# A change to a kernel

A Trainium2 kernel in raw Bass. Each change is traced through the code before it is run; then its result is given, and at the end why.

## The inputs

From the reference program:

~~~python
kernel_name = 'mk_conv_preact_d4_conv_nchw64_r2_9d4c15'
~~~

The reference program's inputs, by name, type and shape:

~~~text
x: float32 [2, 32, 64, 64]
L0_conv_conv_w: float32 [32, 32, 3, 3]
L0_conv_off_w: float32 [18, 32, 3, 3]
L0_conv_off_b: float32 [18]
L0_conv_mask_w: float32 [9, 32, 3, 3]
L0_conv_mask_b: float32 [9]
L0_conv_gamma: float32 [32]
L0_conv_beta: float32 [32]
L1_conv_weight: float32 [32, 32, 1, 1]
L1_conv_alpha_x: float32 []
L1_conv_alpha_w: float32 []
L2_conv_offset_w: float32 [18, 32, 3, 3]
L2_conv_offset_b: float32 [18]
L2_conv_deform_w: float32 [32, 32, 3, 3]
L2_conv_deform_b: float32 [32]
L3_conv_w1: float32 [32, 32]
L3_conv_b1: float32 [32]
L3_conv_w2: float32 [32, 32]
L3_conv_b2: float32 [32]
L3_conv_w3: float32 [32, 32]
L3_conv_b3: float32 [32]
~~~

## The kernel

This version passes the check below. Parts that the changes do not touch are left out, as marked.

~~~python
import concourse.bass as bass
from concourse import mybir
from contextlib import ExitStack
F32 = mybir.dt.float32
BF16 = mybir.dt.bfloat16
I32 = mybir.dt.int32
U32 = mybir.dt.uint32
ALU = mybir.AluOpType
ACT = mybir.ActivationFunctionType
AXIS_X = mybir.AxisListType.X
B, C, H, W = 2, 32, 64, 64
N = H * W
TAPS = 9
P = 128
TILES = N // P
GRID = H + 1
QPIX = -(-GRID * GRID // P) * P
QTILES = QPIX // P
BLK = 512
NBLK = N // BLK
CORNERS = 4
OFFS = 3 * TAPS
BN_EPS = 1e-5
GN_EPS = 1e-5
POOL_CONSTS = 10 + 12
DEFORMS = 2
SPLITS = 3
PAIRS = TILES // 2
KEY_PAIRS = TILES // 2
FIRST_MERGED = 6
MERGED = (PAIRS - FIRST_MERGED) // 2
CHUNKS = [2] * 8 + [3] * 4 + [2] * 2 + [0] * 2
MERGED_CHUNKS = [2, 2, 3, 3, 1, 2, 3, 3, 1, 2, 3, 3, 2, 2, 0, 0]
SUM_AT = [1, 2, 3, 4, 5, 6, 7]
MERGED_SUM_AT = [2, 3, 6, 7, 10, 11, 14]
SCORES, SUMS, FREE, SAMPLES = 0, 4, 5, 7
def build(nc, x, off_w, off_b, conv_w, gamma, beta, l1_w, l1_ax, l1_aw, off2_w, off2_b, conv2_w, conv2_b,
          w12, b12, w3, b3, out):
    ctx = ExitStack()
    with ctx:
        def sb(name, shape, dt=F32):
            return ctx.enter_context(nc.sbuf_tensor(name, shape, dt))
        def sem(name):
            return ctx.enter_context(nc.semaphore(name))
        quad_table = [[nc.dram_tensor(f"quad_table_{d}_{b}", [QPIX, CORNERS * C], F32, kind="Internal").ap()
                       for b in range(B)] for d in range(DEFORMS)]
        xs = sb("x_state", [C, B, N])
        y_all = sb("y_or_attention", [P, B * N])
        ys = y_all[0:C, :].rearrange("p (b n) -> p b n", b=B)
        att = y_all[:, :].bitcast(BF16).rearrange("p (s n) -> p s n", s=4)
        qa, ka, qb, kb = (att[:, s, :] for s in range(4))
        quads = sb("quads", [P, B, QPIX])
        arena = sb("quad_rows_or_splits", [P, 6144])
        quad_rows = arena[:, 0:QTILES * P].rearrange("p (t e) -> p t e", t=QTILES)
        parts = arena[0:2 * C, :].bitcast(BF16).rearrange("p (s n) -> p s n", s=SPLITS)
        g2 = sb("normed", [2 * C, N])
        scratch = sb("scratch", [P, 4096])
        probs = sb("probs", [P, 2, 2 * BLK])
        gathered = sb("gathered", [P, 2, TAPS * CORNERS * C])
        weighted = sb("weighted", [P, CORNERS * TAPS * C])
        sampled = sb("sampled", [P, 2, TAPS * C])
        vals = sb("vals", [3 * C, 2, 3 * P])
        corner_w = sb("corner_w", [P, B * TILES, TAPS * CORNERS])
        index_f = sb("index_f", [P, B * TILES + 2, TAPS])
        index_u = sb("index_u", [P, 2, TAPS], U32)
        base = sb("base", [P, TILES, TAPS, 2])
        ident = sb("ident", [P, P])
        ident_h = sb("ident_h", [P, P], BF16)
# ... lines 69 to 87 left out
        psum = ctx.enter_context(nc.psum_tensor("psum", [P, 8, BLK], F32))
        def part(n, width, dt=F32):
            a = scratch[:, n:n + width]
            return a if dt == F32 else a.bitcast(dt)
        CO = TILES * TAPS * 2
        offs = part(0, TILES * OFFS)
        flat_offs = part(864, 2 * BLK).rearrange("p (h n) -> p h n", h=2)
        pos = part(864, CO)
# ... lines 96 to 104 left out
        pool_consts = sem("pool_consts"); ident_made = sem("ident_made"); bias_spread = sem("bias_spread")
# ... lines 106 to 109 left out
        rows_turned = sem("rows_turned"); rows_copied = sem("rows_copied")
        rows_stored = [[sem(f"rows_stored_{d}_{b}") for b in range(B)] for d in range(DEFORMS)]
        mask_ready = sem("mask_ready"); index_ready = sem("index_ready")
        gathers = [sem(f"gathers_{u}") for u in range(2)]
        tile_steps = sem("tile_steps"); samples = sem("samples_ready"); turned = sem("samples_turned")
        vals_ready = sem("vals_ready"); outs = sem("outs_done"); outs_read = sem("outs_read")
        bn_out = sem("bn_out")
# ... lines 117 to 127 left out
        SHIFTS = [(sy, sx, [(dy, dx) for dy in range(2) for dx in range(2)
                            if (dy == 1 or sy == 0) and (dx == 1 or sx == 0)]) for sy in range(2) for sx in range(2)]
        N_CONST = 16 * (9 * DEFORMS + 14)
        CHUNK_N = TILES // NBLK * NBLK
        NM_STEPS, SUM_STEPS = 5, 7
        def lin(n, scale=1, off=0):
            var, step, start = n
            if isinstance(var, int):
                return (var * step + start) * scale + off
            return var * (step * scale) + (start * scale + off)
        def wait(eng, semaphore, value):
            if not isinstance(value, int) or value > 0:
                eng.wait_ge(semaphore, value)
        def norm_at(stage, b):
            return [(0, 0), (0, 1), (0, B), (1, 0), (2, 0), (1, 1), (2, 1), (3, 0), (3, 1)].index((stage, b))
        def phase(d, b):
            return B * d + b
        def pair_of(i, step=1, start=0):
            return (i, step, start)
        def tile_no(d, b, pair, u):
            var, step, start = pair
            return (var, 2 * step, 2 * start + TILES * phase(d, b) + u)
        def merged_pair(j, t):
            var, step, start = j
            return (var, 2 * step, 2 * start + FIRST_MERGED + t // 2), t % 2
        def quad_write(op, q, d, b, on_scalar=False):
            dy, dx = q // 2, q % 2
            dst = quads[C * q:C * q + C, b, 0:GRID * GRID].rearrange("p (y x) -> p y x", x=GRID)
            dst = dst[:, 1 - dy:1 - dy + H, 1 - dx:1 - dx + W]
            src = xs[:, b, :].rearrange("p (y x) -> p y x", x=W)
            n = norm_at(2 * d, b)
            if on_scalar:
                return op(dst, src, ACT.Identity, scale=norm[:, n, 0:1], bias=norm[:, n, 1:2])
            return op(dst, src, norm[:, n, 0:1], norm[:, n, 1:2], ALU.mult, ALU.add)
        def signs(b):
            return y_all[C * 2:C * 3, b * N:(b + 1) * N]
        @block.sync
        def _(sp):
            for b in range(B):
                sp.dma_start(xs[:, b, :], x[b].rearrange("c h w -> c (h w)")).then_inc(x_loaded[b], 16)
            sp.wait_ge(pool_consts, 2)
            for d, w in enumerate((off_w, off2_w)):
                for s, (sy, sx, cover) in enumerate(SHIFTS):
                    for dy, dx in cover:
                        q = 2 * dy + dx
                        sp.dma_start(off_w_sb[d][C * q:C * q + C, s, 0:OFFS - TAPS * d],
                                     w[sy + dy, sx + dx]).then_inc(consts_loaded, 16)
            sp.dma_start(off_b_row[:, 0, :], off_b).then_inc(consts_loaded, 16)
            sp.dma_start(off_b_row[:, 1, 0:2 * TAPS], off2_b).then_inc(consts_loaded, 16)
            for d, w in enumerate((conv_w, conv2_w)):
                sp.dma_start(conv_w_sb[d][:, :, :], w.rearrange("g p o -> p g o")).then_inc(consts_loaded, 16)
            for j, v in enumerate((gamma, beta, conv2_b)):
                sp.dma_start(col[:, j:j + 1], v).then_inc(consts_loaded, 16)
            for j, v in enumerate((l1_ax, l1_aw)):
                sp.dma_start(alpha[:, j:j + 1], v.to_broadcast([C, 1])).then_inc(consts_loaded, 16)
            sp.dma_start(l1_tmp[:, 0, :], l1_w).then_inc(consts_loaded, 16)
            sp.dma_start(w12_sb[0:C, :], w12).then_inc(consts_loaded, 16)
            sp.dma_start(w12_sb[C:C + 1, :], b12).then_inc(consts_loaded, 16)
            sp.dma_start(w3_sb[0:C, 0:C], w3).then_inc(consts_loaded, 16)
            sp.dma_start(w3_sb[C:C + 1, 0:C], b3).then_inc(consts_loaded, 16)
            for d in range(DEFORMS):
                for b in range(B):
                    for g0, g1 in ((0, 3), (3, 6), (6, 9)):
                        t0, t1 = 4 * g0, min(4 * g1, QTILES)
                        sp.wait_ge(rows_copied, 9 * phase(d, b) + g1)
                        sp.dma_start(quad_table[d][b].rearrange("(t p) e -> p t e", p=P)[:, t0:t1, :],
                                     quad_rows[:, t0:t1, :]).then_inc(rows_stored[d][b], 16)
            for b in range(B):
                sp.wait_ge(f_parts, b + 1)
                if b:
                    sp.wait_ge(summed, KEY_PAIRS * NBLK * b)
                hi, mid, lo = (parts[:, s, :] for s in range(SPLITS))
                for dst, at, src in ((qa, 0, hi), (qa, 1, hi), (qa, 2, mid), (qa, 3, mid), (qb, 0, hi), (qb, 1, lo)):
                    sp.dma_start(dst[C * at:C * at + C, :], src[0:C, :]).then_inc(spread[b], 16)
                for dst, at, src in ((ka, 0, hi), (ka, 1, mid), (ka, 2, hi), (ka, 3, mid), (kb, 0, lo), (kb, 1, hi)):
                    sp.dma_start(dst[C * at:C * at + C, :], src[C:2 * C, :]).then_inc(spread[b], 16)
                sp.wait_ge(x_final, NBLK * (b + 1))
                sp.dma_start(out[b].rearrange("c h w -> c (h w)"), xs[:, b, :]).then_inc(out_stored, 16)
            sp.wait_ge(out_stored, 16 * B)
        @block.gpsimd
        def _(pool):
            made = [0]
            def const(ins):
                made[0] += 1
                ins.then_inc(pool_consts, 1)
                pool.wait_ge(pool_consts, made[0])
            for d in range(DEFORMS):
                const(pool.memset(off_w_sb[d][:, :, :], 0.0))
            for b in range(B):
                const(pool.memset(quads[:, b, :], 0.0))
            const(pool.memset(eps[:, :], GN_EPS))
            const(pool.memset(ident[:, :], 0.0))
            pool.affine_select(out=ident[:, :], in_=ident[:, :], compare_op=ALU.not_equal, fill=1.0, base=0,
                               pattern=[[-1, P]], channel_multiplier=1).then_inc(ident_made, 1)
            pool.wait_ge(ident_made, 1)
            pool.tensor_copy(ident_h[:, :], ident[:, :]).then_inc(ident_made, 1)
            pool.wait_ge(ident_made, 2)
            const(pool.memset(ones[:, :], 1.0))
            const(pool.memset(w3_sb[0:C, C:2 * C], 0.0))
            const(pool.memset(w3_sb[C:C + 1, C:2 * C], 1.0))
            const(pool.memset(index_f[:, :, :], 0.0))
            for h in range(2):
                rows = slice(64 * h, 64 * h + 64)
                for ky in range(3):
                    const(pool.iota(base[rows, :, 3 * ky:3 * ky + 3, 0], [[2, TILES], [0, 3]], base=h + ky,
                                    channel_multiplier=0, allow_small_or_imprecise_dtypes=True))
                    const(pool.iota(base[rows, :, 3 * ky:3 * ky + 3, 1], [[0, TILES], [1, 3]], base=0,
                                    channel_multiplier=1, allow_small_or_imprecise_dtypes=True))
            assert made[0] == POOL_CONSTS
            for d in range(DEFORMS):
                pool.wait_ge(norm_ready, norm_at(2 * d, 0) + 1)
                quad_write(pool.tensor_scalar, 3, d, 0).then_inc(quads_ready, 1)
                def gather(b, u):
                    for k in range(TAPS):
                        pool.indirect_dma_start(
                            out=gathered[:, u, k * CORNERS * C:(k + 1) * CORNERS * C], out_offset=None,
                            in_=quad_table[d][b],
                            in_offset=bass.IndirectOffsetOnAxis(ap=index_u[:, u, k:k + 1], axis=0),
                        ).then_inc(gathers[u], 16)
                for b in range(B):
                    pool.wait_ge(rows_stored[d][b], 48)
                    if b == 0:
                        pool.wait_ge(index_ready, d + 1)
                        gather(b, 0)
                        gather(b, 1)
                    with pool.Fori(1 if b == 0 else 0, PAIRS) as i:
                        for u in range(2):
                            pool.wait_ge(samples, lin(tile_no(d, b, pair_of(i), u), 1, -1))
                            pool.nop(nofuse=True)
                            gather(b, u)
        @block.vector
        def _(v):
            count = [0]
            def step(ins):
                count[0] += 1
                ins.then_inc(dve, 1)
                v.wait_ge(dve, count[0])
            def normalise(n, tensor, gammas=None):
                for j, piece in enumerate(tensor):
                    last = v.bn_stats(stats[:, j, :], piece)
# ... lines 268 to 281 left out
            def pieces(t, b):
                return [t[:, b, BLK * j:BLK * j + BLK] for j in range(NBLK)]
            def two_quads(d, b):
                normalise(norm_at(2 * d, b), pieces(xs, b))
                for q in range(2):
                    quad_write(v.tensor_scalar, q, d, b).then_inc(quads_ready, 1)
            def offsets_of(d):
                width = OFFS - TAPS * d
                return offs[:, 0:TILES * width].rearrange("p (t c) -> p t c", c=width), width
            def corners(d, b):
                o, width = offsets_of(d)
                for h in range(2):
                    v.wait_ge(convs_turned, 2 * phase(d, b) + h + 1)
                    for g in range(4):
                        t = 16 * h + 4 * g
                        last = v.tensor_tensor(
                            o[:, t:t + 4, :],
                            psum[:, FREE + h, :].rearrange("p (t g c) -> p g t c", g=4, c=C)[:, g, :, 0:width],
                            off_b_all[:, d, None, 0:width].to_broadcast([P, 4, width]), ALU.add)
                last.then_inc(offs_ready, 1)
                v.wait_ge(offs_ready, phase(d, b) + 1)
                p4 = pos.rearrange("p (t k) -> p t k", t=TILES)
                step(v.tensor_tensor(p4, o[:, :, 0:2 * TAPS], base[:, :, :, :].rearrange("p t k c -> p t (k c)"), ALU.add))
                step(v.tensor_scalar(pos, pos, 0.0, float(H + 1), ALU.max, ALU.min))
                step(v.tensor_copy(floor_i, pos))
                step(v.tensor_copy(floor_f, floor_i))
                step(v.tensor_tensor(above, floor_f, pos, ALU.is_gt))
                step(v.tensor_tensor(floor_f, floor_f, above, ALU.subtract))
                step(v.tensor_scalar(floor_f, floor_f, float(H), None, ALU.min))
            def indices(d, b):
                o, width = offsets_of(d)
                fr = frac[:, :, :, :, :].rearrange("p t k c w -> p (t k c) w")
                step(v.tensor_tensor(fr[:, :, 1], pos, floor_f, ALU.subtract))
                step(v.tensor_scalar(fr[:, :, 0], fr[:, :, 1], -1.0, 1.0, ALU.mult, ALU.add))
                tk = frac[:, :, :, :, :].rearrange("p t k c w -> p (t k) c w")
                if d == 0:
                    v.wait_ge(mask_ready, b + 1)
                    step(v.tensor_tensor(frac[:, :, :, 0, :], frac[:, :, :, 0, :],
                                         o[:, :, 2 * TAPS:, None].to_broadcast([P, TILES, TAPS, 2]), ALU.mult))
                mine = slice(TILES * b, TILES * b + TILES)
                cw = corner_w[:, mine, :].rearrange("p t (k y x) -> p (t k) y x", k=TAPS, y=2)
                for dx in range(2):
                    v.tensor_tensor(cw[:, :, :, dx], tk[:, :, 0, :],
                                    tk[:, :, 1, dx:dx + 1].to_broadcast([P, TILES * TAPS, 2]),
                                    ALU.mult)
                ff = floor_f.rearrange("p (t k c) -> p t k c", t=TILES, c=2)
                v.scalar_tensor_tensor(index_f[:, mine, :], ff[:, :, :, 0], float(GRID), ff[:, :, :, 1],
                                       ALU.mult, ALU.add).then_inc(indexed, 1)
                v.wait_ge(indexed, phase(d, b) + 1)
                if b == 0:
                    v.tensor_copy(index_u[:, :, :], index_f[:, 0:2, :]).then_inc(index_ready, 1)
            def weight_corners(d, b, pair, u):
                n = tile_no(d, b, pair, u)
                var, stp, start = pair
                v.wait_ge(gathers[u], lin((var, stp, start + PAIRS * phase(d, b)), 16 * TAPS, 16 * TAPS))
                nxt = lin((var, 2 * stp, 2 * start + TILES * b + u + 2))
                own = lin((var, 2 * stp, 2 * start + TILES * b + u))
                if isinstance(nxt, int):
                    rows, cols = slice(nxt, nxt + 1), slice(own, own + 1)
                else:
                    rows, cols = bass.ds(nxt, 1), bass.ds(own, 1)
                v.tensor_copy(index_u[:, u, :], index_f[:, rows, :].rearrange("p a k -> p (a k)"))
                wait(v, samples, lin(n))
                v.tensor_tensor(
                    weighted[:, :].rearrange("p (q k c) -> p k q c", q=CORNERS, c=C),
                    gathered[:, u, :].rearrange("p (k q c) -> p k q c", k=TAPS, q=CORNERS),
                    corner_w[:, cols, :].rearrange("p a (k q) -> p (a k) q", q=CORNERS)
                    [:, :, :, None].to_broadcast([P, TAPS, CORNERS, C]), ALU.mult).then_inc(tile_steps, 1)
            def sum_corners(d, b, pair, u):
                n = tile_no(d, b, pair, u)
                v.wait_ge(tile_steps, lin(n, 2, 1))
                half = 2 * TAPS * C
                v.tensor_tensor(weighted[:, 0:half], weighted[:, 0:half], weighted[:, half:2 * half], ALU.add)\
                    .then_inc(tile_steps, 1)
                v.wait_ge(tile_steps, lin(n, 2, 2))
                wait(v, turned, lin(n, 1, -1))
                v.tensor_tensor(sampled[:, u, :], weighted[:, 0:half // 2], weighted[:, half // 2:half], ALU.add)\
                    .then_inc(samples, 1)
            def finish(pair, u):
                v.wait_ge(outs, lin(tile_no(1, 1, pair, u), 1, 1))
                var, stp, start = pair
                at = lin((var, 2 * stp, 2 * start + u), P)
                here = slice(at, at + P) if isinstance(at, int) else bass.ds(at, P)
                v.scalar_tensor_tensor(xs[:, 1, here], psum[0:C, SAMPLES, 3 * P:4 * P], col[:, 2:3], xs[:, 1, here],
                                       ALU.add, ALU.add).then_inc(outs_read, 1)
            def do_pair(d, b, pair):
                for u in range(2):
                    weight_corners(d, b, pair, u)
                    sum_corners(d, b, pair, u)
                    if (d, b) == (1, 1):
                        finish(pair, u)
            def pairs(d, b, beside):
                for i in range(len(beside)):
                    do_pair(d, b, pair_of(i))
                    for work in beside[i]:
                        work()
                if (d, b) != (1, 1):
                    with v.Fori(len(beside), PAIRS) as i:
                        do_pair(d, b, pair_of(i))
# ... lines 381 to 509 left out
            v.wait_ge(x_loaded[0], 16)
            v.wait_ge(pool_consts, POOL_CONSTS)
            two_quads(0, 0)
            corners(0, 0)
            indices(0, 0)
            v.wait_ge(x_loaded[1], 16)
            pairs(0, 0, [[lambda: two_quads(0, 1)], [], [], [lambda: corners(0, 1)], [lambda: indices(0, 1)]])
            pairs(0, 1, [])
            v.wait_ge(outs_read, TILES * B)
            normalise(norm_at(0, B), pieces(ys, 0) + pieces(ys, 1), (col[:, 0:1], col[:, 1:2]))
            v.wait_ge(l1w_tanh, 1)
# ... lines 521 to 547 left out
            attention(1)
        @block.scalar
        def _(act):
            act.wait_ge(pool_consts, 5)
            def deviation(n):
                act.wait_ge(var_ready, n + 1)
                act.activation(mv[:, n, 2:3], mv[:, n, 1:2], ACT.Sqrt, bias=eps[:, :]).then_inc(dev_ready, 1)
            def other_quads(d, b):
                n = norm_at(2 * d, b)
                deviation(n)
                act.wait_ge(norm_ready, n + 1)
                for q in (2, 3) if b else (2,):
                    quad_write(act.activation, q, d, b, on_scalar=True).then_inc(quads_ready, 1)
            def copy_offsets(d, b):
                ph = phase(d, b)
                wait(act, indexed, ph)
                for h in range(2):
                    act.wait_ge(convs, 2 * ph + h + 1)
                    act.activation(flat_offs[:, h, :], psum[:, FREE + h, :], ACT.Identity).then_inc(convs_copied, 1)
            def masks(b):
                act.wait_ge(offs_ready, b + 1)
                o = offs[:, 0:TILES * OFFS].rearrange("p (t c) -> p t c", c=OFFS)[:, :, 2 * TAPS:]
                act.activation(o, o, ACT.Sigmoid).then_inc(mask_ready, 1)
            def rows(d, b):
                ph = phase(d, b)
                if ph:
                    act.wait_ge(rows_stored[(ph - 1) // B][(ph - 1) % B], 48)
                for g in range(9):
                    act.wait_ge(rows_turned, 9 * ph + g + 1)
                    m = min(4, QTILES - 4 * g)
                    act.activation(quad_rows[:, 4 * g:4 * g + m, :].rearrange("p t e -> p (t e)"),
                                   psum[:, SCORES + (9 * ph + g) % 2, 0:m * P], ACT.Identity).then_inc(rows_copied, 1)
            def tile(d, b, pair, u):
                n = tile_no(d, b, pair, u)
                act.wait_ge(turned, lin(n, 1, 1))
                act.activation(vals[:, u, :], psum[0:3 * C, SAMPLES, 0:3 * P], ACT.Identity).then_inc(vals_ready, 1)
            def finish(d, b, pair, u):
                n = tile_no(d, b, pair, u)
                act.wait_ge(outs, lin(n, 1, 1))
                var, stp, start = pair
                at = lin((var, 2 * stp, 2 * start + u), P)
                here = slice(at, at + P) if isinstance(at, int) else bass.ds(at, P)
                bias = {} if d == 0 else {"bias": col[:, 2:3]}
                act.activation(ys[:, b, here], psum[0:C, SAMPLES, 3 * P:4 * P], ACT.Identity, **bias)\
                    .then_inc(outs_read, 1)
            def do_pair(d, b, pair):
                for u in range(2):
                    tile(d, b, pair, u)
                    if (d, b) != (1, 1):
                        finish(d, b, pair, u)
            def pairs(d, b, beside):
                for i in range(len(beside)):
                    do_pair(d, b, pair_of(i))
                    for work in beside[i]:
                        work()
                if (d, b) != (1, 1):
                    act.preload_act_table(ACT.Identity)
                    with act.Fori(len(beside), PAIRS) as i:
                        do_pair(d, b, pair_of(i))
            def l1_tanh_and_sign(b):
                act.wait_ge(l1_g, b + 1)
                if b:
                    act.wait_ge(l1_signs, b)
# ... lines 611 to 653 left out
            copy_offsets(0, 0)
            masks(0)
            rows(0, 0)
            pairs(0, 0, [[lambda: other_quads(0, 1)], [lambda: copy_offsets(0, 1)], [], [lambda: masks(1), lambda: rows(0, 1)], []])
            pairs(0, 1, [])
            n = norm_at(0, B)
            deviation(n)
            act.activation(l1_tmp[:, 1, :], l1_tmp[:, 0, :], ACT.Tanh, scale=alpha[:, 1:2])
# ... lines 662 to 679 left out
        def _(pe):
            pe.wait_ge(consts_loaded, N_CONST)
            pe.wait_ge(pool_consts, POOL_CONSTS)
            pe.wait_ge(ident_made, 2)
            pe.matmul(psum[:, SAMPLES, 0:OFFS + 2 * TAPS], ones[0:1, :],
                      off_b_row[:, :, :].rearrange("p d c -> p (d c)")[:, 0:OFFS + 2 * TAPS],
                      start=True, stop=True).then_inc(bias_spread, 1)
            def offsets(d, b):
                ph = phase(d, b)
                pe.wait_ge(quads_ready, 4 * (ph + 1))
                wait(pe, offs_ready, ph)
                grid = quads[:, b, 0:GRID * GRID].rearrange("p (y x) -> p y x", x=GRID)
                for h in range(2):
                    for s, (sy, sx, _) in enumerate(SHIFTS):
                        for g in range(4):
                            y = 8 * (4 * h + g) + sy
                            last = pe.matmul(psum[C * g:C * g + C, FREE + h, :].rearrange("p (y x) -> p y x", x=W),
                                             off_w_sb[d][:, s, :], grid[:, y:y + 8, sx:sx + W],
                                             start=s == 0, stop=s == 3)
                    last.then_inc(convs, 1)
            def turn_offsets(d, b):
                for h in range(2):
                    pe.wait_ge(convs_copied, 2 * phase(d, b) + h + 1)
                    for t in range(4):
                        last = pe.transpose(psum[:, FREE + h, P * t:P * t + P], flat_offs[:, h, P * t:P * t + P],
                                            ident[:, :])
                    last.then_inc(convs_turned, 1)
            def rows(d, b):
                ph = phase(d, b)
                for g in range(9):
                    wait(pe, rows_copied, 9 * ph + g - 1)
                    for t in range(4 * g, min(4 * g + 4, QTILES)):
                        last = pe.transpose(psum[:, SCORES + (9 * ph + g) % 2, P * (t - 4 * g):P * (t - 4 * g) + P],
                                            quads[:, b, P * t:P * t + P], ident[:, :])
                    last.then_inc(rows_turned, 1)
            def turn(d, b, pair, u):
                n = tile_no(d, b, pair, u)
                pe.wait_ge(samples, lin(n, 1, 1))
# ... lines 718 to 729 left out
            def do_pair(d, b, pair):
                for u in range(2):
                    turn(d, b, pair, u)
                    convolve(d, b, pair, u)
            def pairs(d, b, beside):
                for i in range(len(beside)):
                    do_pair(d, b, pair_of(i))
                    for work in beside[i]:
                        work()
                if (d, b) != (1, 1):
                    with pe.Fori(len(beside), PAIRS) as i:
                        do_pair(d, b, pair_of(i))
# ... lines 742 to 837 left out
            offsets(0, 0)
            turn_offsets(0, 0)
            rows(0, 0)
            pairs(0, 0, [[], [lambda: offsets(0, 1)], [lambda: turn_offsets(0, 1)], [lambda: rows(0, 1)], []])
            pairs(0, 1, [])
            l1_products(0)
            offsets(1, 0)
# ... lines 845 to 848 left out
            pairs(1, 1, [[], [lambda: l3_projections(0)], [lambda: l3_values(0)],
                         [lambda: pe.wait_ge(f3_ready, 4), lambda: pe.wait_ge(spread[0], 16 * 12),
                          lambda: score_chunks(0, first, range(CHUNK_N // 2))],
                         [lambda: score_chunks(0, first, range(CHUNK_N // 2, CHUNK_N))],
# ... lines 853 to 861 left out
def kernel(**inputs):
# ... lines 863 to 884 left out
    for name, v in arrays.items():
        v = np.ascontiguousarray(v)
        fed[f"in_{name}"] = v
        args.append(nc.dram_tensor(f"in_{name}", v.shape, mybir.dt.from_np(v.dtype), kind="ExternalInput").ap())
    args.append(nc.dram_tensor("out_x", (B, C, H, W), F32, kind="ExternalOutput").ap())
# ... lines 890 to 893 left out
~~~

## The check

Each version is built for the chip and then run in the instruction-level simulator with its race detector on. The run must end, and the outputs must be finite and agree with the reference within bounds. A version can fail by a data race, a semaphore race, a deadlock, NaN or inf, wrong values, a read of memory that it has not written, or a refusal by the build. The simulator fills memory that was never written with NaN and refuses most reads of bytes that still belong to an earlier tile.

## Change 1, to the kernel above

~~~diff
--- before.py
+++ after.py
@@ -14,15 +14,21 @@
 P = 128
 TILES = N // P
 GRID = H + 1
-QPIX = -(-GRID * GRID // P) * P
+PITCH = W + 2
+QPIX = -(-GRID * PITCH // P) * P
 QTILES = QPIX // P
 BLK = 512
 NBLK = N // BLK
 CORNERS = 4
+GROUPS = TILES // 4
+WINDOW = 5
+NEAR = 3
+LEAD = 2 * PITCH + 4
+TAIL = 4
 OFFS = 3 * TAPS
 BN_EPS = 1e-5
 GN_EPS = 1e-5
-POOL_CONSTS = 10 + 12
+POOL_CONSTS = 11 + 12
 DEFORMS = 2
 SPLITS = 3
 PAIRS = TILES // 2
@@ -44,6 +50,8 @@
             return ctx.enter_context(nc.semaphore(name))
         quad_table = [[nc.dram_tensor(f"quad_table_{d}_{b}", [QPIX, CORNERS * C], F32, kind="Internal").ap()
                        for b in range(B)] for d in range(DEFORMS)]
+        padded = [nc.dram_tensor(f"padded_image_{b}", [LEAD + QPIX + TAIL, C], F32, kind="Internal").ap()
+                  for b in range(B)]
         xs = sb("x_state", [C, B, N])
         y_all = sb("y_or_attention", [P, B * N])
         ys = y_all[0:C, :].rearrange("p (b n) -> p b n", b=B)
@@ -52,17 +60,26 @@
         quads = sb("quads", [P, B, QPIX])
         arena = sb("quad_rows_or_splits", [P, 6144])
         quad_rows = arena[:, 0:QTILES * P].rearrange("p (t e) -> p t e", t=QTILES)
+        windows = arena[:, QTILES * P:QTILES * P + 2 * WINDOW * WINDOW * C].rearrange(
+            "p (u y e) -> p u y e", u=2, y=WINDOW)
         parts = arena[0:2 * C, :].bitcast(BF16).rearrange("p (s n) -> p s n", s=SPLITS)
         g2 = sb("normed", [2 * C, N])
         scratch = sb("scratch", [P, 4096])
-        probs = sb("probs", [P, 2, 2 * BLK])
+        work = sb("probs_or_products", [P, 4 * BLK + CORNERS * TAPS * C])
+        probs = work[:, 0:4 * BLK].rearrange("p (u n) -> p u n", u=2)
+        weighted = work[:, 4 * BLK:4 * BLK + CORNERS * TAPS * C]
+        products = work[:, 0:NEAR * NEAR * TAPS * C]
         gathered = sb("gathered", [P, 2, TAPS * CORNERS * C])
-        weighted = sb("weighted", [P, CORNERS * TAPS * C])
+        hats = sb("hats", [P, B * GROUPS * 2, 2, TAPS, NEAR])
+        near_w = sb("near_w", [P, TAPS, NEAR * NEAR])
+        reach = sb("reach", [P, 4])
+        in_reach = sb("in_reach", [1, B], U32)
+        zeros = sb("zeros", [P, LEAD * C // P])
         sampled = sb("sampled", [P, 2, TAPS * C])
         vals = sb("vals", [3 * C, 2, 3 * P])
         corner_w = sb("corner_w", [P, B * TILES, TAPS * CORNERS])
         index_f = sb("index_f", [P, B * TILES + 2, TAPS])
-        index_u = sb("index_u", [P, 2, TAPS], U32)
+        index_u = sb("index_u", [P, 4, TAPS], U32)
         base = sb("base", [P, TILES, TAPS, 2])
         ident = sb("ident", [P, P])
         ident_h = sb("ident_h", [P, P], BF16)
@@ -110,6 +127,11 @@
         rows_turned = sem("rows_turned"); rows_copied = sem("rows_copied")
         rows_stored = [[sem(f"rows_stored_{d}_{b}") for b in range(B)] for d in range(DEFORMS)]
         mask_ready = sem("mask_ready"); index_ready = sem("index_ready")
+        padded_stored = [sem(f"padded_stored_{b}") for b in range(B)]
+        window_loads = [sem(f"window_loads_{u}") for u in range(2)]
+        far_gathers = [[sem(f"far_gathers_{b}_{u}") for u in range(2)] for b in range(B)]
+        reach_ready = sem("reach_ready"); reach_turned = sem("reach_turned"); reach_known = sem("reach_known")
+        near_steps = sem("near_steps")
         gathers = [sem(f"gathers_{u}") for u in range(2)]
         tile_steps = sem("tile_steps"); samples = sem("samples_ready"); turned = sem("samples_turned")
         vals_ready = sem("vals_ready"); outs = sem("outs_done"); outs_read = sem("outs_read")
@@ -147,12 +169,17 @@
         def tile_no(d, b, pair, u):
             var, step, start = pair
             return (var, 2 * step, 2 * start + TILES * phase(d, b) + u)
+        def window_tile(b, group, slot, u):
+            var, step, start = group
+            return (var, 4 * step, 4 * start + TILES * b + 2 * slot + u)
+        def rows_at(value, size=1):
+            return slice(value, value + size) if isinstance(value, int) else bass.ds(value, size)
         def merged_pair(j, t):
             var, step, start = j
             return (var, 2 * step, 2 * start + FIRST_MERGED + t // 2), t % 2
         def quad_write(op, q, d, b, on_scalar=False):
             dy, dx = q // 2, q % 2
-            dst = quads[C * q:C * q + C, b, 0:GRID * GRID].rearrange("p (y x) -> p y x", x=GRID)
+            dst = quads[C * q:C * q + C, b, 0:GRID * PITCH].rearrange("p (y x) -> p y x", x=PITCH)
             dst = dst[:, 1 - dy:1 - dy + H, 1 - dx:1 - dx + W]
             src = xs[:, b, :].rearrange("p (y x) -> p y x", x=W)
             n = norm_at(2 * d, b)
@@ -185,6 +212,11 @@
             sp.dma_start(w12_sb[C:C + 1, :], b12).then_inc(consts_loaded, 16)
             sp.dma_start(w3_sb[0:C, 0:C], w3).then_inc(consts_loaded, 16)
             sp.dma_start(w3_sb[C:C + 1, 0:C], b3).then_inc(consts_loaded, 16)
+            for b in range(B):
+                sp.dma_start(padded[b][0:LEAD, :].rearrange("r c -> (r c)").rearrange("(p n) -> p n", p=P),
+                             zeros[:, :]).then_inc(padded_stored[b], 16)
+                sp.dma_start(padded[b][LEAD + QPIX:LEAD + QPIX + TAIL, :].rearrange("r c -> (r c)")
+                             .rearrange("(p n) -> p n", p=P), zeros[:, 0:1]).then_inc(padded_stored[b], 16)
             for d in range(DEFORMS):
                 for b in range(B):
                     for g0, g1 in ((0, 3), (3, 6), (6, 9)):
@@ -192,6 +224,9 @@
                         sp.wait_ge(rows_copied, 9 * phase(d, b) + g1)
                         sp.dma_start(quad_table[d][b].rearrange("(t p) e -> p t e", p=P)[:, t0:t1, :],
                                      quad_rows[:, t0:t1, :]).then_inc(rows_stored[d][b], 16)
+                        if d == 0:
+                            sp.dma_start(padded[b][LEAD + P * t0:LEAD + P * t1, :].rearrange("(t p) c -> p t c", p=P),
+                                         quad_rows[:, t0:t1, 3 * C:4 * C]).then_inc(padded_stored[b], 16)
             for b in range(B):
                 sp.wait_ge(f_parts, b + 1)
                 if b:
@@ -226,6 +261,7 @@
             const(pool.memset(w3_sb[0:C, C:2 * C], 0.0))
             const(pool.memset(w3_sb[C:C + 1, C:2 * C], 1.0))
             const(pool.memset(index_f[:, :, :], 0.0))
+            const(pool.memset(zeros[:, :], 0.0))
             for h in range(2):
                 rows = slice(64 * h, 64 * h + 64)
                 for ky in range(3):
@@ -237,24 +273,52 @@
             for d in range(DEFORMS):
                 pool.wait_ge(norm_ready, norm_at(2 * d, 0) + 1)
                 quad_write(pool.tensor_scalar, 3, d, 0).then_inc(quads_ready, 1)
-                def gather(b, u):
+                def gather(b, u, rows, done):
                     for k in range(TAPS):
                         pool.indirect_dma_start(
                             out=gathered[:, u, k * CORNERS * C:(k + 1) * CORNERS * C], out_offset=None,
                             in_=quad_table[d][b],
-                            in_offset=bass.IndirectOffsetOnAxis(ap=index_u[:, u, k:k + 1], axis=0),
-                        ).then_inc(gathers[u], 16)
+                            in_offset=bass.IndirectOffsetOnAxis(ap=index_u[:, rows, k:k + 1], axis=0),
+                        ).then_inc(done, 16)
+                def await_samples(n):
+                    pool.wait_ge(samples, lin(n, 1, 1))
+                    pool.nop(nofuse=True)
+                def windowed_pair(b, group, near):
+                    with pool.If(near == 0):
+                        for u in range(2):
+                            await_samples(window_tile(b, group, 0, u))
+                            gather(b, u, 2 + u, far_gathers[b][u])
+                def gathered_pair(b, group, near):
+                    var, step, start = group
+                    last = (var, step, start - 1)
+                    for u in range(2):
+                        if b == 0 or not isinstance(var, int):
+                            await_samples(window_tile(b, last, 0, u))
+                            with pool.If(near == 0):
+                                await_samples(window_tile(b, last, 1, u))
+                        else:
+                            await_samples(window_tile(b, last, 1, u))
+                        gather(b, u, u, gathers[u])
                 for b in range(B):
                     pool.wait_ge(rows_stored[d][b], 48)
                     if b == 0:
                         pool.wait_ge(index_ready, d + 1)
-                        gather(b, 0)
-                        gather(b, 1)
-                    with pool.Fori(1 if b == 0 else 0, PAIRS) as i:
                         for u in range(2):
-                            pool.wait_ge(samples, lin(tile_no(d, b, pair_of(i), u), 1, -1))
-                            pool.nop(nofuse=True)
-                            gather(b, u)
+                            gather(b, u, u, gathers[u])
+                    if d == 0:
+                        pool.wait_ge(reach_known, b + 1)
+                        near = pool.value_load(in_reach[0:1, b:b + 1], min_val=0, max_val=1)
+                        if b:
+                            gathered_pair(b, (0, 0, 0), near)
+                        windowed_pair(b, (0, 0, 0), near)
+                        with pool.Fori(1, GROUPS) as i:
+                            gathered_pair(b, (i, 1, 0), near)
+                            windowed_pair(b, (i, 1, 0), near)
+                    else:
+                        with pool.Fori(1 if b == 0 else 0, PAIRS) as i:
+                            for u in range(2):
+                                await_samples((i, 2, TILES * phase(d, b) + u - 2))
+                                gather(b, u, u, gathers[u])
         @block.vector
         def _(v):
             count = [0]
@@ -325,30 +389,47 @@
                                     tk[:, :, 1, dx:dx + 1].to_broadcast([P, TILES * TAPS, 2]),
                                     ALU.mult)
                 ff = floor_f.rearrange("p (t k c) -> p t k c", t=TILES, c=2)
-                v.scalar_tensor_tensor(index_f[:, mine, :], ff[:, :, :, 0], float(GRID), ff[:, :, :, 1],
+                v.scalar_tensor_tensor(index_f[:, mine, :], ff[:, :, :, 0], float(PITCH), ff[:, :, :, 1],
                                        ALU.mult, ALU.add).then_inc(indexed, 1)
                 v.wait_ge(indexed, phase(d, b) + 1)
                 if b == 0:
-                    v.tensor_copy(index_u[:, :, :], index_f[:, 0:2, :]).then_inc(index_ready, 1)
-            def weight_corners(d, b, pair, u):
-                n = tile_no(d, b, pair, u)
-                var, stp, start = pair
-                v.wait_ge(gathers[u], lin((var, stp, start + PAIRS * phase(d, b)), 16 * TAPS, 16 * TAPS))
-                nxt = lin((var, 2 * stp, 2 * start + TILES * b + u + 2))
-                own = lin((var, 2 * stp, 2 * start + TILES * b + u))
-                if isinstance(nxt, int):
-                    rows, cols = slice(nxt, nxt + 1), slice(own, own + 1)
-                else:
-                    rows, cols = bass.ds(nxt, 1), bass.ds(own, 1)
-                v.tensor_copy(index_u[:, u, :], index_f[:, rows, :].rearrange("p a k -> p (a k)"))
+                    v.tensor_copy(index_u[:, 0:2, :], index_f[:, 0:2, :]).then_inc(index_ready, 1)
+            def hat_weights(b):
+                delta = part(864 + CO, CO)
+                step(v.tensor_tensor(delta, pos, base[:, :, :, :].rearrange("p t k c -> p (t k c)"), ALU.subtract))
+                mine = hats[:, 2 * GROUPS * b:2 * GROUPS * (b + 1)]
+                by_tile = mine.rearrange("p (g f) c k j -> p g f (c k) j", f=2)
+                for f in range(2):
+                    for c in range(2):
+                        src = delta.rearrange("p (g f k c) -> p g f k c", g=GROUPS, f=4, c=2)[:, :, 2 + f, :, c]
+                        v.tensor_scalar(by_tile[:, :, f, TAPS * c:TAPS * c + TAPS, 0], src, -1.0, 0.0, ALU.mult, ALU.max)
+                        last = v.tensor_scalar(by_tile[:, :, f, TAPS * c:TAPS * c + TAPS, 2], src, 0.0, None, ALU.max)
+                step(last)
+                flat = mine.rearrange("p t c k j -> p j (t c k)")
+                step(v.tensor_tensor(flat[:, 1, :], flat[:, 0, :], flat[:, 2, :], ALU.add))
+                v.reduce_max(reach[:, b:b + 1], flat[:, 1, :], AXIS_X).then_inc(reach_ready, 1)
+                v.wait_ge(reach_ready, b + 1)
+                step(v.tensor_scalar(flat[:, 1, :], flat[:, 1, :], -1.0, 1.0, ALU.mult, ALU.add))
+                o, _ = offsets_of(0)
+                m = o.rearrange("p (g f) c -> p g f c", f=4)
+                for f in range(2):
+                    rows_w = by_tile[:, :, f, 0:TAPS, :]
+                    last = v.tensor_tensor(rows_w, rows_w, m[:, :, 2 + f, 2 * TAPS:, None]
+                                           .to_broadcast([P, GROUPS, TAPS, NEAR]), ALU.mult)
+                step(last)
+                v.wait_ge(reach_turned, b + 1)
+                step(v.reduce_max(reach[0:1, 2 + b:3 + b], psum[0:1, FREE, 0:P], AXIS_X))
+                v.tensor_scalar(in_reach[:, b:b + 1], reach[0:1, 2 + b:3 + b], 1.0, None, ALU.is_lt)\
+                    .then_inc(reach_known, 1)
+                v.wait_ge(reach_known, b + 1)
+            def corner_products(n, cols, u):
                 wait(v, samples, lin(n))
                 v.tensor_tensor(
                     weighted[:, :].rearrange("p (q k c) -> p k q c", q=CORNERS, c=C),
                     gathered[:, u, :].rearrange("p (k q c) -> p k q c", k=TAPS, q=CORNERS),
-                    corner_w[:, cols, :].rearrange("p a (k q) -> p (a k) q", q=CORNERS)
+                    corner_w[:, rows_at(cols), :].rearrange("p a (k q) -> p (a k) q", q=CORNERS)
                     [:, :, :, None].to_broadcast([P, TAPS, CORNERS, C]), ALU.mult).then_inc(tile_steps, 1)
-            def sum_corners(d, b, pair, u):
-                n = tile_no(d, b, pair, u)
+            def corner_sums(n, u):
                 v.wait_ge(tile_steps, lin(n, 2, 1))
                 half = 2 * TAPS * C
                 v.tensor_tensor(weighted[:, 0:half], weighted[:, 0:half], weighted[:, half:2 * half], ALU.add)\
@@ -357,6 +438,53 @@
                 wait(v, turned, lin(n, 1, -1))
                 v.tensor_tensor(sampled[:, u, :], weighted[:, 0:half // 2], weighted[:, half // 2:half], ALU.add)\
                     .then_inc(samples, 1)
+            def weight_corners(d, b, pair, u):
+                var, stp, start = pair
+                v.wait_ge(gathers[u], lin((var, stp, start + GROUPS * B + PAIRS * b), 16 * TAPS, 16 * TAPS))
+                own = lin((var, 2 * stp, 2 * start + TILES * b + u))
+                v.tensor_copy(index_u[:, u, :], index_f[:, rows_at(own + 2), :].rearrange("p a k -> p (a k)"))
+                corner_products(tile_no(d, b, pair, u), own, u)
+            def sum_corners(d, b, pair, u):
+                corner_sums(tile_no(d, b, pair, u), u)
+            def gathered_tile(b, group, u):
+                n = window_tile(b, group, 0, u)
+                var, stp, start = group
+                v.wait_ge(gathers[u], lin((var, stp, start + GROUPS * b), 16 * TAPS, 16 * TAPS))
+                for rows, ahead in ((u, 4), (2 + u, 2)):
+                    v.tensor_copy(index_u[:, rows, :],
+                                  index_f[:, rows_at(lin(n, 1, ahead)), :].rearrange("p a k -> p (a k)"))
+                corner_products(n, lin(n), u)
+                corner_sums(n, u)
+            def windowed_tile(b, group, u, near):
+                n = window_tile(b, group, 1, u)
+                var, stp, start = group
+                v.wait_ge(window_loads[u], lin((var, stp, start + GROUPS * b), 32, 32))
+                with v.If(near == 1):
+                    h = hats[:, rows_at(lin((var, 2 * stp, 2 * start + 2 * GROUPS * b + u))), :, :, :]\
+                        .rearrange("p t c k j -> p (t c) k j")
+                    v.wait_ge(samples, lin(n))
+                    v.tensor_tensor(near_w[:, :, :].rearrange("p k (y x) -> p k y x", y=NEAR),
+                                    h[:, 0, :, :, None].to_broadcast([P, TAPS, NEAR, NEAR]),
+                                    h[:, 1, :, None, :].to_broadcast([P, TAPS, NEAR, NEAR]), ALU.mult)\
+                        .then_inc(tile_steps, 1)
+                    v.wait_ge(tile_steps, lin(n, 2, 1))
+                    win = windows[:, u, :, :].rearrange("p y (x c) -> p y x c", c=C)
+                    out9 = products.rearrange("p (d ky kx c) -> p d ky kx c", d=NEAR * NEAR, ky=3, c=C)
+                    w9 = near_w[:, :, :].rearrange("p (ky kx) d -> p d ky kx", ky=3)
+                    for dy in range(NEAR):
+                        for dx in range(NEAR):
+                            d9 = NEAR * dy + dx
+                            last = v.tensor_tensor(out9[:, d9], win[:, dy:dy + 3, dx:dx + 3, :],
+                                                   w9[:, d9, :, :, None].to_broadcast([P, 3, 3, C]), ALU.mult)
+                    last.then_inc(tile_steps, 1)
+                    v.wait_ge(tile_steps, lin(n, 2, 2))
+                    wait(v, turned, lin(n, 1, -1))
+                    v.reduce_sum(sampled[:, u, :], products.rearrange("p (d n) -> p n d", d=NEAR * NEAR), AXIS_X)\
+                        .then_inc(samples, 1)
+                with v.If(near == 0):
+                    v.wait_ge(far_gathers[b][u], lin(group, 16 * TAPS, 16 * TAPS))
+                    corner_products(n, lin(n), u)
+                    corner_sums(n, u)
             def finish(pair, u):
                 v.wait_ge(outs, lin(tile_no(1, 1, pair, u), 1, 1))
                 var, stp, start = pair
@@ -370,6 +498,23 @@
                     sum_corners(d, b, pair, u)
                     if (d, b) == (1, 1):
                         finish(pair, u)
+            def grouped_pairs(b, beside):
+                near = v.value_load(in_reach[0:1, b:b + 1], min_val=0, max_val=1) if b == 0 else None
+                for i in range(len(beside)):
+                    for u in range(2):
+                        if i % 2:
+                            windowed_tile(b, (0, 0, i // 2), u, near)
+                        else:
+                            gathered_tile(b, (0, 0, i // 2), u)
+                    for job in beside[i]:
+                        job()
+                if b:
+                    near = v.value_load(in_reach[0:1, b:b + 1], min_val=0, max_val=1)
+                with v.Fori(len(beside) // 2, GROUPS) as i:
+                    for u in range(2):
+                        gathered_tile(b, (i, 1, 0), u)
+                    for u in range(2):
+                        windowed_tile(b, (i, 1, 0), u, near)
             def pairs(d, b, beside):
                 for i in range(len(beside)):
                     do_pair(d, b, pair_of(i))
@@ -512,9 +657,11 @@
             two_quads(0, 0)
             corners(0, 0)
             indices(0, 0)
+            hat_weights(0)
             v.wait_ge(x_loaded[1], 16)
-            pairs(0, 0, [[lambda: two_quads(0, 1)], [], [], [lambda: corners(0, 1)], [lambda: indices(0, 1)]])
-            pairs(0, 1, [])
+            grouped_pairs(0, [[lambda: two_quads(0, 1)], [], [], [lambda: corners(0, 1)],
+                              [lambda: indices(0, 1), lambda: hat_weights(1)], []])
+            grouped_pairs(1, [])
             v.wait_ge(outs_read, TILES * B)
             normalise(norm_at(0, B), pieces(ys, 0) + pieces(ys, 1), (col[:, 0:1], col[:, 1:2]))
             v.wait_ge(l1w_tanh, 1)
@@ -572,6 +719,8 @@
                 ph = phase(d, b)
                 if ph:
                     act.wait_ge(rows_stored[(ph - 1) // B][(ph - 1) % B], 48)
+                    if ph <= B:
+                        act.wait_ge(padded_stored[ph - 1], 80)
                 for g in range(9):
                     act.wait_ge(rows_turned, 9 * ph + g + 1)
                     m = min(4, QTILES - 4 * g)
@@ -604,6 +753,40 @@
                     act.preload_act_table(ACT.Identity)
                     with act.Fori(len(beside), PAIRS) as i:
                         do_pair(d, b, pair_of(i))
+            def load_window(b, group, u):
+                var, stp, start = group
+                for half in range(2):
+                    first = lin((var, 4 * stp, 4 * start + 2 + u), 2 * PITCH * C,
+                                (LEAD - 2 * PITCH - 2 + half * PITCH) * C)
+                    src = bass.AP(padded[b].tensor, first, [[C, W], [PITCH * C, WINDOW], [1, WINDOW * C]])
+                    act.dma_start(windows[W * half:W * half + W, u, :, :], src).then_inc(window_loads[u], 16)
+            def grouped_pairs(b, beside):
+                def windowed_pair(group, nxt_b, nxt):
+                    for u in range(2):
+                        pair = (group[0], 2 * group[1], 2 * group[2] + 1)
+                        tile(0, b, pair, u)
+                        finish(0, b, pair, u)
+                        if nxt is not None:
+                            load_window(nxt_b, nxt, u)
+                if b == 0:
+                    act.wait_ge(padded_stored[0], 80)
+                    for u in range(2):
+                        load_window(0, (0, 0, 0), u)
+                for i in range(len(beside)):
+                    if i % 2:
+                        windowed_pair((0, 0, i // 2), b, (0, 0, i // 2 + 1))
+                    else:
+                        do_pair(0, b, pair_of(i))
+                    for job in beside[i]:
+                        job()
+                act.preload_act_table(ACT.Identity)
+                with act.Fori(len(beside) // 2, GROUPS - 1) as i:
+                    do_pair(0, b, (i, 2, 0))
+                    windowed_pair((i, 1, 0), b, (i, 1, 1))
+                do_pair(0, b, pair_of(PAIRS - 2))
+                if b == 0:
+                    act.wait_ge(padded_stored[1], 80)
+                windowed_pair((0, 0, GROUPS - 1), b + 1, (0, 0, 0) if b == 0 else None)
             def l1_tanh_and_sign(b):
                 act.wait_ge(l1_g, b + 1)
                 if b:
@@ -654,8 +837,9 @@
             copy_offsets(0, 0)
             masks(0)
             rows(0, 0)
-            pairs(0, 0, [[lambda: other_quads(0, 1)], [lambda: copy_offsets(0, 1)], [], [lambda: masks(1), lambda: rows(0, 1)], []])
-            pairs(0, 1, [])
+            grouped_pairs(0, [[lambda: other_quads(0, 1)], [lambda: copy_offsets(0, 1)], [],
+                              [lambda: masks(1), lambda: rows(0, 1)], [], []])
+            grouped_pairs(1, [])
             n = norm_at(0, B)
             deviation(n)
             act.activation(l1_tmp[:, 1, :], l1_tmp[:, 0, :], ACT.Tanh, scale=alpha[:, 1:2])
@@ -688,7 +872,7 @@
                 ph = phase(d, b)
                 pe.wait_ge(quads_ready, 4 * (ph + 1))
                 wait(pe, offs_ready, ph)
-                grid = quads[:, b, 0:GRID * GRID].rearrange("p (y x) -> p y x", x=GRID)
+                grid = quads[:, b, 0:GRID * PITCH].rearrange("p (y x) -> p y x", x=PITCH)
                 for h in range(2):
                     for s, (sy, sx, _) in enumerate(SHIFTS):
                         for g in range(4):
@@ -704,6 +888,9 @@
                         last = pe.transpose(psum[:, FREE + h, P * t:P * t + P], flat_offs[:, h, P * t:P * t + P],
                                             ident[:, :])
                     last.then_inc(convs_turned, 1)
+            def turn_reach(b):
+                pe.wait_ge(reach_ready, b + 1)
+                pe.transpose(psum[0:1, FREE, 0:P], reach[:, b:b + 1], ident[:, :]).then_inc(reach_turned, 1)
             def rows(d, b):
                 ph = phase(d, b)
                 for g in range(9):
@@ -838,7 +1025,9 @@
             offsets(0, 0)
             turn_offsets(0, 0)
             rows(0, 0)
-            pairs(0, 0, [[], [lambda: offsets(0, 1)], [lambda: turn_offsets(0, 1)], [lambda: rows(0, 1)], []])
+            turn_reach(0)
+            pairs(0, 0, [[], [lambda: offsets(0, 1)], [lambda: turn_offsets(0, 1)], [lambda: rows(0, 1)],
+                         [lambda: turn_reach(1)], []])
             pairs(0, 1, [])
             l1_products(0)
             offsets(1, 0)
~~~

### Trace

1. Hunks in order.
- Constants: `PITCH=66`, `QPIX=4352`, `QTILES=34`, `GROUPS=8`, `LEAD=136`, `TAIL=4`, `POOL_CONSTS=23`.
- DRAM `padded[b]`, 4492 rows of 32.
- SBUF: `windows` in `arena`; `probs`, `weighted`, `products` in `work`; new `hats`, `near_w`, `reach`, `in_reach`, `zeros`; `index_u` has 4 rows.
- Semaphores: `padded_stored`, `window_loads`, `far_gathers`, `reach_ready`, `reach_turned`, `reach_known`, unused `near_steps`.
- Helpers `window_tile`, `rows_at`; `quad_write` uses `PITCH`.
- SP: two DMAs from `zeros` and three from `quad_rows` per `padded[b]`.
- GpSimd: memset of `zeros`; grouped gathers under `If(near == 0)`.
- VectorE: `hat_weights`, `gathered_tile`, `windowed_tile`, `grouped_pairs`; new `gathers` count.
- ScalarE: wait on `padded_stored`, `load_window`, `grouped_pairs`.
- TensorE: `PITCH`, `turn_reach` into bank `FREE`.

2. Shapes. 65·66 = 4290 rounds up to 4352, the same 34 tiles as 4225 did. `windows` ends at 4352 + 1600 = 5952, inside 6144 and clear of `quad_rows`. `zeros` has 136·32/128 = 34 columns; the tail of 128 elements matches `zeros[:, 0:1]`. `products` takes 2592 of 3200 columns.

3. Space, bytes per partition: 32768 + 32768 + 34816 + 24576 + 16384 + 16384 + 12800 + 9216 + 6912 + 324 + 16 + 8 + 136 + 2304 + 3072 + 9216 + 2376 + 144 + 2304 + 512 + 256 = 207292. About 212992 is usable, which leaves 5700 for the allocations of lines 69 to 87. Those are left out, so the total cannot be formed.

4. Who writes `zeros` before SP reads it? The `const` increments of `pool_consts` run: `off_w_sb` 1 and 2, `quads` 3 and 4, `eps` 5, `ident` 6, `ones` 7, `w3_sb` 8 and 9, `index_f` 10, `zeros` 11, twelve iotas up to 23. That agrees with `POOL_CONSTS`.
The readers are `sp.dma_start(padded[b][0:LEAD, :]..., zeros[:, :])` and the tail DMA from `zeros[:, 0:1]`. SP's only wait before them is `sp.wait_ge(pool_consts, 2)`. Between that wait and the new DMAs stand 32 constant loads (9·2 + 14) and no wait. The next wait, on `rows_copied`, comes after the new DMAs.
Value 2 covers only the `off_w_sb` memsets. The Trainium skill, "DMA: Bandwidth & Descriptors", states that DMA engines do not wait on semaphores and that any wait happens on the issuing sequencer before dispatch. In the other direction, GpSimd does not wait on `padded_stored` before its memset. The write and the four reads of `zeros` are therefore unordered on every schedule. If the DMA is early it reads unwritten bytes for the margins of `padded`.

5. `padded_stored[b]`: 2 + 3 DMAs give 80, and every wait asks for the full 80. ScalarE's `rows` waits for it at ph 1 (`[0]`) and ph 2 (`[1]`) before overwriting `quad_rows`. The first `load_window` of each image follows such a wait.

6. Window addresses. Quad 3 has dy = dx = 1, so pixel (y, x) lies at row `LEAD` + 66y + x. Tile t, half h is y = 2t + h. `first` is (132t + 2 + 66h)·32, which is row `LEAD` + 66(y − 2) − 2. Tile 2: first row 266. Tile 18, half 0: 2378. Tile 31, half 1, x = 63, last window cell: `LEAD` + 65·66 + 65 = 4491, the last row of 4492. `base` holds y + ky in coordinates padded by one, so the hat centre dy = 1 reads image row y + ky − 1. Columns 64 and 65 stay at the zeros of the `quads` memset. That last cell is in the tail, whose source is `zeros`.

7. `windows[u]` reuse. ScalarE's `tile` waits `turned` ≥ n + 1; TensorE's `turn` first waits `samples` ≥ n + 1, raised by the `reduce_sum` after all nine products. The reload follows that. VectorE waits `window_loads[u]` at 32, 64, ..., 256 for b = 0 and 288 to 512 for b = 1. ScalarE issues one pair before the loop, three in the unrolled part, four in `Fori(3, 7)` and one for the next image: eight groups each. The increment of `turned` is in a left-out part of `turn`.

8. Gathers. `gathers[u]` rises by 144 per group: 144 to 1152 for b = 0, up to 2304 for b = 1. The d = 1 wait starts at (16 + 0)·144 + 144 = 2448, the next full count. Group 1 waits `samples` ≥ 1 + u, plus ≥ 3 + u when far, so `gathered[u]` is free in both branches. Image 1, group 0 waits 31 + u. Far gathers wait for tile 4g + u to be sampled; the copy into `index_u[2 + u]` precedes that in `gathered_tile`. The highest `index_f` row is 61 + 4 = 65 of 66. Rows 32 and 33 are read at group 7, after `indices(0, 1)` beside pair 4.

9. `products` overlaps `weighted` in columns 2048 to 2591. Each tile starts with a wait on `samples` ≥ n, raised by the last reader of either. Both branches add 2 to `tile_steps` and 1 to `samples`, so the counts hold whichever way `near` falls. The users of `probs` are left out.

10. Bank `FREE`. `turn_reach(b)` waits `reach_ready`, raised after `corners` waited on `offs_ready` for its PSUM reads. `offsets(0, 1)` waits `quads_ready` ≥ 8, which needs `two_quads(0, 1)`, placed after the `step` on `reduce_max` out of PSUM. A cycle? VectorE waits `reach_turned` ≥ 2 after pair 4; TensorE reaches `turn_reach(1)` after its pair 4, whose samples already exist. It proceeds.

11. `hat_weights`. Each stage ends in `step` or the `reach_ready` wait. `in_reach` is read after `reach_known` on both engines. Operands have at most three free dims, at most one PSUM input, and start at partition 0; GpSimd touches no PSUM. `delta` sits at `scratch` columns 1440 to 2015; what else is placed there is in lines 96 to 104, left out. The Trainium skill does not say how the builder treats `value_load`, `If` inside `Fori`, or a uint32 output of `is_lt`.

12. Weighing. The semaphore counts, addresses and bank uses close. One printed fault remains: the memset of `zeros` is increment 11, and SP reads `zeros` having waited for 2. It is missing on every schedule and is met at the very start, before any sampling. A build refusal for space or for the new control flow would come earlier, but the first rests on unseen lines and the second on what the Trainium skill does not say. If the DMA runs before the memset, a read of unwritten memory could be reported instead; the lack of order holds either way. The version is expected to fail with a data race on `zeros` between GpSimd's memset and SP's DMA.

Verdict before the run: it fails with a data race (chance of passing: 4 in 100).

### Result

The version failed with a data race.

~~~text
RaceCondition: Single-core race (core 0)
READ(zeros) without proper synchronization with prior op WRITE(zeros) which is Pool instruction #18, but this READ is only synchronized with Pool instructions through #6. The current op is SDMA packets on HWDGE queue of SP (qSPDynamicHW) engines 0,1,2,3,4,5,6,7,8,9,10,11,12,13,14,15 (#34 on engine 0).
Prior Instruction I-181 :  PL Memset wait:S[pool_consts]>=10 out=[dt.float32@zeros_set:[[34, 128], [1, 34]]] mode=Const constant=0  update:S[pool_consts]++1
Current Instruction I-87 :  SP DMACopy out=[dt.float32@padded_image_0_set:[[34, 128], [1, 34]]] in=[dt.float32@zeros_set:[[34, 128], [1, 34]]] queue=qSPDynamicHW mode=Copy oob_is_err=True cce_op=AluOpType.bypass single_packet=False ant_dge_precooked=True  update:S[padded_stored_0]+=16
~~~

## Trying a fix

Step 4 found this fault. The message's prior operation, Pool #18, is the `zeros` memset that raises `pool_consts` to 11; the current operation is SP's head DMA into `padded[0]`, synchronized only through Pool #6. SP needs a wait for 11 before all four `zeros` reads.

~~~diff
--- before.py
+++ after.py
@@ -214,4 +214,5 @@
             sp.dma_start(w3_sb[C:C + 1, 0:C], b3).then_inc(consts_loaded, 16)
             for b in range(B):
+                sp.wait_ge(pool_consts, 11)
                 sp.dma_start(padded[b][0:LEAD, :].rearrange("r c -> (r c)").rearrange("(p n) -> p n", p=P),
                              zeros[:, :]).then_inc(padded_stored[b], 16)
~~~

The memset of `zeros` is the eleventh `const`, and GpSimd's later increments follow it in order, so 11 covers it. GpSimd needs nothing from SP up to that point, so no cycle arises. No count or allocation changes. The remaining risk is a fault that the early stop hid: the branches on `near`, the window loads, or a scratch overlap in left-out lines. The printed waits for these close, so a pass is likely. Chance of passing: 83 in 100.

The patched version passed the check.

The pass confirms the cause and that the version held no second fault the check reports; the patched version was not run on a chip. The wait at 11 covers the constants up to and including the memset of `zeros`, so it cures the fault; its repeat for the second image adds nothing. SP gives up issuing these copies before the eleventh increment. "The printed waits for these close" cannot hold for `scratch` lines left out: that part was a guess.

## Why change 1 failed

The rule comes from the code: `const` raises `pool_consts` by one per instruction, so an access on another engine must be ordered after the memset it needs, by a wait for at least that memset's count or through another wait. In the original kernel SP's wait for 2 was enough, because of the `const` memsets SP needed only the two of `off_w_sb` finished before loading into them.

A chip has the same missing order (not run): an early DMA would put stale SBUF bytes into the margins of `padded`. `load_window` starts at row 266, so it never reads the 136 lead rows; it brings only the tail rows 4488 to 4491 into `windows`, for tile 31. The `near == 1` branch multiplies them by a weight that the clamp of `pos` at 65 makes zero, so only a stale NaN or inf would reach the sum.

The trace in hindsight. Step 4 decided it, and the message confirms both the pair and the count. Two statements of step 11 are false. Not all that shares `delta`'s columns is left out, since the printed `flat_offs = part(864, 2 * BLK)` covers columns 864 to 1887 and overlaps `delta` from 1440. Nor does each stage of `hat_weights` end in `step` or the `reach_ready` wait: the last, which writes `in_reach`, ends in the wait on `reach_known`. Neither touched the verdict.

The first result settles the build doubts of steps 3, 11 and 12: the version was built and ran, so neither space nor the new control flow was refused, and the report was a race, not a read of unwritten memory. Steps 3, 7, 9 and 11 rested partly on left-out lines (the remaining allocations, `turn`, the users of `probs`, the layout of `scratch`) and said so. The trace named no second fault, and the pass of the patched version shows none that the check reports.

To carry over. When a change adds a memset to a counted list of constants, number its increment and compare that with the wait value of every engine that reads or overwrites the bytes it sets, DMA-issuing engines included: the wait must reach that number unless something else, such as another wait, gives the order. If the memset is moved earlier, renumber the waits on the constants that it passes.
